# A change to a kernel

A Trainium2 kernel in Tile for eight cores. Each change is traced through the code before it is run; then its result is given, and at the end why.

## The inputs

From the reference program:

~~~python
kernel_name = 'mk_prb_d2_jaxref_r8_a4b85e'
~~~

The reference program's inputs, by name, type and shape, before any split over the cores:

~~~text
L0_attn_x: bfloat16 [32, 256, 128]
L0_attn_Wq: bfloat16 [128, 128]
L0_attn_Wk: bfloat16 [128, 128]
L0_attn_Wv: bfloat16 [128, 128]
L0_attn_Wo: bfloat16 [128, 128]
L0_attn_bo: bfloat16 [128]
L0_ffn_W_qkv: bfloat16 [128, 384]
L0_ffn_b_qkv: bfloat16 [384]
L0_ffn_W_gate: bfloat16 [128, 8]
L0_ffn_b_gate: bfloat16 [8]
L0_ffn_W_experts: bfloat16 [8, 128, 128]
L0_ffn_b_experts: bfloat16 [8, 128]
L1_attn_w_qkv: bfloat16 [384, 128]
L1_attn_w_out: bfloat16 [128, 128]
L1_ffn_w_gate: bfloat16 [352, 128]
L1_ffn_w_up: bfloat16 [352, 128]
L1_ffn_w_down: bfloat16 [128, 352]
~~~

## The kernel

This version passes the check below.

~~~python
import numpy as np
from concourse import mybir
import concourse.bass as bass
from concourse.masks import make_identity
F32 = mybir.dt.float32
F16 = mybir.dt.float16
BF = mybir.dt.bfloat16
I32 = mybir.dt.int32
A = mybir.AluOpType
AF = mybir.ActivationFunctionType
AX = mybir.AxisListType
HA, HK, HB, HG, HD = 8.30552932, 1.00422505, -0.36296846, 0.32713824, -1.89198251
FS = 2.0 ** 15
LN_FS = float(np.log(FS))
FMAX = float(FS * (1 - np.arccos(0.999) / np.pi) ** 16)
FMIN = float(FS * (1 - np.arccos(-0.999) / np.pi) ** 16)
GUARD = 1e-5
SLIM = 9.0
W8 = ("core_a", "core_b", "hbm")
def input_shard_spec():
    return {"L0_attn_x": (W8, None, None)}
def kernel(tc, ins, outs):
    nc = tc.nc
    V, S, P, T, SY = nc.vector, nc.scalar, nc.gpsimd, nc.tensor, nc.sync
    out = outs[0]
    from contextlib import ExitStack
    with ExitStack() as st:
        cst = st.enter_context(tc.tile_pool(name="cst", bufs=1))
        wk = st.enter_context(tc.tile_pool(name="wk", bufs=2))
        sc = st.enter_context(tc.tile_pool(name="sc", bufs=2, space=bass.MemoryType.PSUM))
        pop = st.enter_context(tc.tile_pool(name="pop", bufs=2, space=bass.MemoryType.PSUM))
        ms = st.enter_context(tc.tile_pool(name="ms", bufs=2, space=bass.MemoryType.PSUM))
        def ctile(shape, dt, name):
            return cst.tile(shape, dt, name=name)
        def SCT():
            return sc.tile([128, 1024], F32, name="sct")
        def MST(dt=F32):
            return ms.tile([128, 512 if dt == F32 else 1024], dt, name="mst")
        x = ctile([128, 4, 2, 128], BF, "x")
        xin = ins["L0_attn_x"]
        wqkv = ctile([128, 384], BF, "wqkv")
        wsq = ctile([128, 4, 128], BF, "wsq")
        bq = ctile([128, 2], BF, "bq")
        brow = ctile([1, 128 + 8 + 256], BF, "brow")
        wgate = ctile([128, 8], BF, "wgate")
        wexp = ctile([128, 8, 128], BF, "wexp")
        bexp = ctile([8, 128], BF, "bexp")
        w1 = ctile([128, 3, 128], BF, "w1")
        w1o = ctile([128, 128], BF, "w1o")
        wf = ctile([128, 1120], BF, "wf")
        V.memset(wf[:], 0.0)
        SY.dma_start(out=x[:, 0], in_=xin[0].rearrange("(p t) d -> p t d", t=2))
        S.dma_start(out=wqkv[:], in_=ins["L0_ffn_W_qkv"][:, :])
        SY.dma_start(out=bq[:], in_=ins["L0_ffn_b_qkv"][0:256].rearrange("(a p) -> p a", p=128))
        SY.dma_start(out=x[:, 1], in_=xin[1].rearrange("(p t) d -> p t d", t=2))
        SY.dma_start(out=brow[:, 0:128], in_=ins["L0_ffn_b_qkv"][256:384].rearrange("(o n) -> o n", o=1))
        for i, n in enumerate(("L0_attn_Wq", "L0_attn_Wk", "L0_attn_Wv", "L0_attn_Wo")):
            (P, SY)[i % 2].dma_start(out=wsq[:, i], in_=ins[n][:, :])
        for b in (2, 3):
            SY.dma_start(out=x[:, b], in_=xin[b].rearrange("(p t) d -> p t d", t=2))
        SY.dma_start(out=wgate[:], in_=ins["L0_ffn_W_gate"][:, :])
        SY.dma_start(out=brow[:, 128:136], in_=ins["L0_ffn_b_gate"][:].rearrange("(o n) -> o n", o=1))
        for c in (136, 264):
            SY.dma_start(out=brow[:, c:c + 128], in_=ins["L0_attn_bo"][:].rearrange("(o n) -> o n", o=1))
        SY.dma_start(out=wexp[:], in_=ins["L0_ffn_W_experts"][:, :, :].rearrange("e d f -> d e f"))
        P.dma_start(out=bexp[:], in_=ins["L0_ffn_b_experts"][:, :])
        ET = mybir.EngineType
        LE = "natural_log_exp_and_others"
        order = st.enter_context(ExitStack())
        order.enter_context(tc.manual_schedule(engines={ET.Activation, ET.DVE, ET.PE}))
        S.preload_act_table_set(LE)
        idf = ctile([128, 128], F32, "idf")
        make_identity(nc, idf[:])
        P.dma_start(out=w1[:], in_=ins["L1_attn_w_qkv"][:, :].rearrange("(a p) d -> p a d", p=128))
        P.dma_start(out=w1o[:], in_=ins["L1_attn_w_out"][:, :])
        for i, n in enumerate(("L1_ffn_w_gate", "L1_ffn_w_up")):
            P.dma_start(out=wf[:, 384 * i:384 * i + 256].rearrange("p (a d) -> p a d", a=2),
                         in_=ins[n][0:256, :].rearrange("(a p) d -> p a d", p=128))
            P.dma_start(out=wf[0:96, 384 * i + 256:384 * i + 384], in_=ins[n][256:352, :])
        P.dma_start(out=wf[:, 768:1120], in_=ins["L1_ffn_w_down"][:, :])
        id16 = ctile([128, 128], F16, "id16")
        V.tensor_copy(id16[:], idf[:])
        idb = ctile([128, 128], BF, "idb")
        V.tensor_copy(idb[:], idf[:])
        eps5 = ctile([128, 1], F32, "eps5")
        V.memset(eps5[:], 1e-5)
        def ln_stats(src, tagp):
            n = len(src)
            bs = wk.tile([128, n, 6], F32, name="bs" + tagp)
            mv = wk.tile([128, n, 2], F32, name="mv" + tagp)
            for i in range(n):
                V.bn_stats(bs[:, i], src[i])
            for i in range(n):
                V.bn_aggr(mv[:, i], bs[:, i])
            return mv
        sqb = ctile([128, 1], F32, "sqb")
        V.memset(sqb[:], 0.5 + GUARD)
        hkb = ctile([128, 1], F32, "hkb")
        V.memset(hkb[:], HK)
        hgb = ctile([128, 1], F32, "hgb")
        V.memset(hgb[:], HG + LN_FS)
        xnT = ctile([128, 8, 128], F16, "xnT")
        xnL = ctile([128, 8, 128], F16, "xnL")
        kst = ctile([96, 2, 4, 256], F16, "kst")
        qst = ctile([96, 4, 2, 4, 256], F16, "qst")
        ks = ctile([128, 4, 256], F16, "ks")
        qs = ctile([128, 4, 4, 256], F16, "qs")
        vv = ctile([128, 8, 2, 16, 9], F16, "vv")
        P.memset(vv[:, :, :, :, 8:9], 1.0)
        bqs = ctile([128, 2], F32, "bqs")
        V.tensor_copy(bqs[:], bq[:])
        V.tensor_scalar(bqs[:, 0:1], bqs[:, 0:1], float(8 ** -0.5), None, A.mult)
        hs = ctile([128, 16], BF, "hs")
        hsf = ctile([128, 16], F32, "hsf")
        V.tensor_reduce(hsf[:], idf[:].rearrange("p (h d) -> p h d", d=8), AX.X, A.add)
        V.tensor_copy(hs[:], hsf[:])
        qkm = ctile([16, 4, 2], F32, "qkm")
        xhs = {}
        def a0(b):
            xs = [x[:, b, 0], x[:, b, 1]]
            mv = ln_stats(xs, "a")
            rs = wk.tile([128, 2], F32, name="rsa")
            S.activation(rs[:], mv[:, :, 1], AF.Ln, bias=eps5[:], scale=1.0)
            S.activation(rs[:], rs[:], AF.Exp, scale=-0.5)
            xhs[b] = mv, rs
        a0(0)
        idL = ctile([128, 128], F16, "idL")
        V.tensor_scalar(idL[:], idf[:], HA / HB, None, A.mult)
        idU = ctile([128, 128], F16, "idU")
        V.tensor_scalar(idU[:], idf[:], HD / HB, None, A.mult)
        one16 = ctile([16, 128], BF, "one16")
        V.memset(one16[:], 1.0)
        nhalf = ctile([128, 2], F32, "nhalf")
        P.memset(nhalf[:], -0.5)
        mk = ctile([128, 4], F32, "mk")
        V.tensor_reduce(mk[:], idf[:].rearrange("p (g j d) -> p j g d", g=4, j=4), AX.XY, A.add)
        ones = ctile([1, 128], F16, "ones")
        V.memset(ones[:], 1.0)
        def a1(b):
            xs = [x[:, b, 0], x[:, b, 1]]
            mv, rs = xhs[b]
            xh = wk.tile([128, 2, 2, 128], F16, name="xh", tag="xh")
            for i in range(2):
                V.tensor_scalar(xh[:, 0, i], xs[i], mv[:, i, 0:1], rs[:, i:i + 1], A.subtract, A.mult)
            xhs[b] = xh, mv, rs
        def a1l(b):
            E = V if b == 0 else P
            xs = [x[:, b, 0], x[:, b, 1]]
            xh, mv, rs = xhs[b]
            xf = wk.tile([128, 2, 128], F32, name="xf", tag="D")
            for i in range(2):
                E.tensor_scalar(xf[:, i], xs[i], mv[:, i, 0:1], rs[:, i:i + 1], A.subtract, A.mult)
            E.tensor_tensor(xh[:, 1], xf[:], xh[:, 0], A.subtract)
        def a2(b, parts=(0, 1)):
            xh = xhs[b][0]
            for hl in parts:
                dst = (xnT, xnL)[hl]
                pt = MST(F16)
                for i in range(2):
                    T.transpose(pt[:, 128 * i:][:, 0:128], xh[:, hl, i], id16[:])
                V.tensor_copy(dst[:, 2 * b:2 * b + 2].rearrange("p i t -> p (i t)"), pt[:, 0:256])
        qes_ = cst.tile([128, 1120], F16, name="qes", tag="wq")
        qes = qes_[:, 0:1024].rearrange("p (b t) -> p b t", b=4)
        def b0(b):
            pq = MST()
            rhs = xnT[:, 2 * b:2 * b + 2].rearrange("p t d -> p (t d)")
            T.matmul(pq[:, 0:256], wqkv[:, 0:128], rhs, start=True, stop=True)
            T.matmul(pq[:, 256:512], wqkv[:, 128:256], rhs, start=True, stop=True)
            qe = qes[:, b]
            V.tensor_scalar(qe, pq[:, 0:256], float(8 ** -0.5), bqs[:, 0:1], A.mult, A.add)
            V.tensor_scalar(ks[:, b], pq[:, 256:512], bqs[:, 1:2], None, A.add)
            for j in range(4):
                (V if b < 2 else P).tensor_scalar(qs[:, j, b], qe, mk[:, j:j + 1], None, A.mult)
        pvs = {}
        def bvm(b):
            pv_ = MST()
            for t in range(2):
                T.matmul(pv_[:, 256 * t:256 * t + 256], xnT[:, 2 * b + t], wvv[:], start=True, stop=False)
                T.matmul(pv_[:, 256 * t + 128:256 * t + 256], ones[:], brow[:, 0:128], start=False, stop=True)
            pvs[b] = pv_
        def bvc(b):
            dst = vv[:, 2 * b:2 * b + 2, :, :, 0:8].rearrange("p t a h d -> p (t a) h d")
            src = pvs[b][:].rearrange("p (ta h d) -> p ta h d", h=16, d=8)
            if b == 0:
                V.tensor_copy(dst, src)
            else:
                S.copy(dst, src)
        def b1(b):
            sq2 = wk.tile([128, 2, 256], BF, name="sq2", tag="E")
            P.tensor_tensor(sq2[:, 0], qes[:, b], qes[:, b], A.mult)
            P.tensor_tensor(sq2[:, 1], ks[:, b], ks[:, b], A.mult)
            sq2s[b] = sq2
        def b2(b):
            pn = MST()
            T.matmul(pn[0:16, :], hs[:], sq2s[b][:].rearrange("p a t -> p (a t)"), start=True, stop=True)
            V.tensor_reduce(qkm[:, b], pn[0:16, :].rearrange("p (a t) -> p a t", a=2), AX.X, A.max)
        sq2s = {}
        pqs, h16s, pts = {}, {}, {}
        def c0(b):
            pq = MST()
            for t in range(2):
                T.matmul(pq[:, 256 * t:256 * t + 256], xnT[:, 2 * b + t], wT[:, 0:2].rearrange("p a d -> p (a d)"), start=True, stop=False)
                T.matmul(pq[:, 256 * t:256 * t + 256], xnL[:, 2 * b + t], wT[:, 0:2].rearrange("p a d -> p (a d)"), start=False, stop=True)
            pqs[b] = pq
        def c1(b):
            pq = pqs[b]
            sq = wk.tile([128, 512], F32, name="sq", tag="A")
            S.activation(sq[:], pq[:], AF.Square)
            n2 = wk.tile([128, 64], F32, name="n2")
            V.tensor_reduce(n2[:], sq[:].rearrange("p (h d) -> p h d", d=8), AX.X, A.add)
            V.tensor_scalar(n2[:], n2[:], 1e-12, None, A.max)
            pqs[b] = (pq, n2)
        def c2(b):
            pq, n2 = pqs[b]
            S.activation(n2[:], n2[:], AF.Ln)
            S.activation(n2[:], n2[:], AF.Exp, scale=-0.5)
            qh = wk.tile([128, 64, 8], F32, name="qh", tag="Q", bufs=1)
            V.tensor_tensor(qh[:], pq[:].rearrange("p (h d) -> p h d", d=8), n2[:].unsqueeze(2).broadcast_to([128, 64, 8]), A.mult)
            h16 = wk.tile([128, 2, 2, 4, 3, 32], F16, name="h16", tag="C")
            qf = qh[:].rearrange("p (t a g h) d -> p t a g (h d)", t=2, a=2, g=4)
            for a in range(2):
                for t in range(2):
                    V.tensor_copy(h16[:, t, a, :, 0], qf[:, t, a])
                    P.tensor_copy(h16[:, t, a, :, 2 - a], h16[:, t, a, :, 0])
                    V.tensor_tensor(h16[:, t, a, :, 1 + a], qf[:, t, a], h16[:, t, a, :, 0], A.subtract)
            h16s[b] = h16
        def c3(b):
            h16, pts[b] = h16s[b], []
            for a in range(2):
                pt = MST(F16)
                for g in range(4):
                    for t in range(2):
                        T.transpose(pt[0:96, 256 * g + 128 * t:][:, 0:128], h16[:, t, a, g].rearrange("p c r -> p (c r)"), id16[:])
                pts[b].append(pt)
        def c4(b):
            qt = wk.tile([96, 1024], F16, name="qt", tag="u16")
            S.copy(qt[:], pts[b][0][0:96, :])
            V.tensor_copy(kst[:, b % 2].rearrange("p g t -> p (g t)"), pts[b][1][0:96, :])
            for j in range(4):
                V.tensor_scalar(qst[:, j, b % 2].rearrange("p g t -> p (g t)"), qt[:], mk[0:96, j:j + 1], None, A.mult)
        u = ctile([128, 2, 8, 1024], F32, "u")
        heads = [(g0 + e, j) for j in range(4) for g0 in (0, 2) for e in range(2)]
        epsd = float(1e-6 * FS)
        sc128 = float(128 ** -0.5)
        x1s = ctile([128, 2, 2, 128], F32, "x1s")
        xTs = ctile([128, 2, 512], F16, "xTs")
        tvs = ctile([128, 2, 512], F16, "tvs")
        pTs = ctile([128, 2, 512], F16, "pTs")
        MG = 1.5 * 2.0 ** 22
        def quant(src, dst, n, tg, cut, tie=None):
            am = wk.tile([128, n], F32, name="am" + tg)
            V.tensor_reduce(am[:], src, AX.X, A.max, apply_absolute_value=True)
            sl = wk.tile([128, n], F32, name="sl" + tg)
            V.tensor_scalar(sl[:], am[:], 1.0 / 6.0, 1e-12, A.mult, A.max)
            iv = wk.tile([128, n], F32, name="iv" + tg)
            V.reciprocal(iv[:], sl[:])
            if tie is not None:
                V.tensor_scalar(iv[:], iv[:], tie, None, A.mult)
            y = wk.tile([128, n, 16], F32, name="y" + tg)
            cc = wk.tile([128, n, 16], F32, name="cc" + tg)
            parts = [(V, slice(0, cut))] if cut else []
            if cut < n:
                parts.insert(0, (P, slice(cut, n)))
            bc = lambda t, r: t[:, r].unsqueeze(2).broadcast_to([128, r.stop - r.start, 16])
            for E, r in parts:
                E.tensor_tensor(y[:, r], src[:, r], bc(iv, r), A.mult)
            for E, r in parts:
                V.tensor_scalar(cc[:, r].bitcast(I32), y[:, r].bitcast(I32), 0x7F800000, None, A.bitwise_and)
                V.tensor_scalar(cc[:, r], cc[:, r], 1.0, MG, A.max, A.mult)
                E.tensor_tensor(y[:, r], y[:, r], cc[:, r], A.add)
                E.tensor_tensor(y[:, r], y[:, r], cc[:, r], A.subtract)
                E.tensor_tensor(dst[:, r], y[:, r], bc(sl, r), A.mult)
        cm = ctile([128, 2, 256], BF, "cm")
        P.memset(cm[:], 0.0)
        for t in range(2):
            P.affine_select(out=cm[:, t].rearrange("p (s k) -> p s k", s=2), in_=cm[:, t].rearrange("p (s k) -> p s k", s=2),
                            compare_op=A.is_ge, fill=-1e30, base=t, pattern=[[-1, 2], [-2, 128]], channel_multiplier=2)
        os16 = ctile([128, 8, 128], F16, "os16")
        def hook(h, k):
            for f in h.get(k, ()):
                f()
        def cscore(pst, ui, b, first):
            for kt in range(2):
                for e in range(2):
                    g, j = heads[2 * ui + e]
                    T.matmul(pst[:, 512 * e + 256 * kt:][:, 0:256], kst[:, b % 2, g, 128 * kt:128 * kt + 128], qst[:, j, b % 2, g],
                             start=first, stop=first)
        def sqrt_pass(b, hooks={}):
            def score(ui):
                pst = SCT()
                cscore(pst, ui, b, True)
                return pst
            nxt = score(0)
            for ui in range(8):
                pst = nxt
                if ui < 7:
                    nxt = score(ui + 1)
                S.activation(u[:, b % 2, ui], pst[:], AF.Sqrt, bias=sqb[:], scale=-0.5)
                hook(hooks, ui)
        def pv(po, b, a, ui, Pt):
            for e in range(2):
                g, j = heads[2 * ui + e]
                h = 4 * g + j
                for t in range(2):
                    for kt in range(2):
                        T.matmul(po[:, t, h], Pt[:, 512 * e + 256 * kt + 128 * t:][:, 0:128], vv[:, 2 * b + kt, a, h],
                                 start=(kt == 0), stop=(kt == 1))
        def soft(b, hooks={}):
            po = pop.tile([128, 2, 16, 9], F32, name="po")
            def score(ui):
                pst = SCT()
                for kt in range(2):
                    for e in range(2):
                        g, j = heads[2 * ui + e]
                        r = slice(32 * g, 32 * g + 32)
                        T.matmul(pst[:, 512 * e + 256 * kt:][:, 0:256], ks[r, b, 128 * kt:128 * kt + 128], qs[r, j, b],
                                 start=True, stop=True, tile_position=(32 * g, 0))
                return pst
            nxt, prev = score(0), None
            for ui in range(8):
                pst = nxt
                if ui < 7:
                    nxt = score(ui + 1)
                p4 = wk.tile([128, 1024], F16, name="p4", tag="B")
                S.activation(p4[:], pst[:], AF.Exp)
                if prev is not None:
                    pv(po, b, 1, ui - 1, prev)
                prev = p4
                hook(hooks, ui)
            return po, prev
        def soft_end(b, pp):
            po, p4 = pp
            pv(po, b, 1, 7, p4)
            rd = wk.tile([128, 2, 16], F32, name="rds")
            V.reciprocal(rd[:], po[:, :, :, 8])
            for t in range(2):
                V.tensor_tensor(os16[:, 2 * b + t].rearrange("p (h d) -> p h d", d=8), po[:, t, :, 0:8], rd[:, t].unsqueeze(2).broadcast_to([128, 16, 8]), A.mult)
        def cos_ln(b, ui):
            uu = u[:, b % 2, ui]
            u16 = wk.tile([128, 1024], F16, name="u16", tag="u16")
            P.tensor_copy(u16[:], uu)
            L = wk.tile([128, 1024], F16, name="L", tag="A")
            S.activation(L[:], uu, AF.Ln, bias=hkb[:], scale=-1.0)
            return u16, L
        def cos_score(b, ui, ul):
            u16, L = ul
            pst = SCT()
            for e in range(2):
                T.matmul(pst[:, 512 * e:512 * e + 512], idU[:], u16[:, 512 * e:512 * e + 512], start=True, stop=False)
            cscore(pst, ui, b, False)
            for e in range(2):
                T.matmul(pst[:, 512 * e:512 * e + 512], idL[:], L[:, 512 * e:512 * e + 512], start=False, stop=True)
            return pst
        def cos(b, hooks={}, first=None, ahead=False):
            po = pop.tile([128, 2, 16, 9], F32, name="po")
            nxt, prev = first or cos_score(b, 0, cos_ln(b, 0)), None
            for ui in range(8):
                pst, follow = nxt, ui < 7 or ahead
                nb, nu = (b, ui + 1) if ui < 7 else (b + 1, 0)
                if follow:
                    ul = cos_ln(nb, nu)
                p4 = wk.tile([128, 1024], F16, name="p4", tag="B")
                S.activation(p4[:], pst[:], AF.Exp, bias=hgb[:], scale=HB)
                V.tensor_scalar(p4[:], p4[:], FMIN, FMAX, A.max, A.min)
                nxt = cos_score(nb, nu, ul) if follow else None
                if prev is not None:
                    pv(po, b, 0, ui - 1, prev)
                prev = p4
                hook(hooks, ui)
            return (po, prev), nxt
        ls = {}
        def cos_end(b, pp):
            po, p4 = pp
            pv(po, b, 0, 7, p4)
            ocs = []
            for t in range(2):
                rd = wk.tile([128, 16], F32, name="rd")
                V.tensor_scalar(rd[:], po[:, t, :, 8], epsd, None, A.add)
                V.reciprocal(rd[:], rd[:])
                oc = wk.tile([128, 16, 8], F16, name="oc")
                V.tensor_tensor(oc[:], po[:, t, :, 0:8], rd[:].unsqueeze(2).broadcast_to([128, 16, 8]), A.mult)
                ocs.append(oc)
            ls[b] = ocs
        def copy(b):
            return S.copy if b >= 3 else V.tensor_copy
        pxs = {}
        def sA(b):
            px = MST()
            p = px[:, 0:256]
            T.matmul(p, ones[:], brow[:, 136:392], start=True, stop=False)
            T.matmul(p, idb[:], x[:, b].rearrange("p t d -> p (t d)"), start=False, stop=False)
            T.matmul(p, id16[:], os16[:, 2 * b:2 * b + 2].rearrange("p t d -> p (t d)"), start=False, stop=False)
            for e in range(8):
                T.matmul(p, id16[:], ysc[:, 2 * b:2 * b + 2, e], start=False, stop=False)
            for t in range(2):
                T.matmul(px[:, 128 * t:128 * t + 128], cT[:, 2 * b + t], bexp[:], start=False, stop=False)
            pxs[b] = px
        def s0(b):
            px = pxs[b]
            pt = MST(F16)
            for t in range(2):
                T.transpose(pt[:, 128 * t:128 * t + 128], ls[b][t][:].rearrange("p h d -> p (h d)"), id16[:])
            oT = wk.tile([128, 2, 128], F16, name="oT")
            copy(b)(oT[:].rearrange("p t d -> p (t d)"), pt[:, 0:256])
            for t in range(2):
                T.matmul(px[:, 128 * t:128 * t + 128], oT[:, t], wT[:, 3], start=False, stop=t == 1)
            x1 = x1s[:, b % 2]
            V.tensor_copy(x1, px[:, 0:256].rearrange("p (t d) -> p t d", t=2))
            mv = ln_stats([x1[:, 0], x1[:, 1]], "b")
            rs = wk.tile([128, 2], F32, name="rsb")
            P.tensor_scalar(rs[:], mv[:, :, 1], 1e-5, None, A.add)
            P.tensor_tensor(rs[:], rs[:], nhalf[:, 0:2], A.pow)
            x2 = wk.tile([128, 2, 128], F32, name="x2", tag="D")
            x216 = wk.tile([128, 2, 128], F16, name="x216")
            for t in range(2):
                V.tensor_scalar(x2[:, t], x1[:, t], mv[:, t, 0:1], rs[:, t:t + 1], A.subtract, A.mult)
            copy(b)(x216[:], x2[:])
            xq = wk.tile([128, 2, 128], F16, name="xq")
            quant(x2[:].rearrange("p t (n s) -> p (t n) s", s=16), xq[:].rearrange("p t (n s) -> p (t n) s", s=16), 16, "x", 16)
            ls[b] = x216, xq
        def s2(b):
            x216, xq = ls[b]
            pt = MST(F16)
            for t in range(2):
                T.transpose(pt[:, 256 + 128 * t:256 + 128 * t + 128], xq[:, t], id16[:])
                T.transpose(pt[:, 128 * t:128 * t + 128], x216[:, t], id16[:])
            copy(b)(xTs[:, b % 2], pt[:, 0:512])
        def s3(b):
            xT = xTs[:, b % 2]
            pa = MST()
            T.matmul(pa[:, 0:256], Gm[:], xT[:, 0:256], start=True, stop=True)
            for t in range(2):
                T.matmul(pa[:, 256 + 128 * t:256 + 128 * t + 128], xT[:, 128 * t:128 * t + 128], Wvo[:], start=True, stop=True)
            copy(b)(tvs[:, b % 2], pa[:])
        pSs = {}
        def s4(b):
            xT, tv = xTs[:, b % 2], tvs[:, b % 2]
            pS = MST()
            for t in range(2):
                T.matmul(pS[:, 256 * t:256 * t + 256], tv[:, 128 * t:128 * t + 128], xT[:, 0:256], start=True, stop=False)
                T.matmul(pS[:, 256 * t:256 * t + 256], idb[:], cm[:, t], start=False, stop=True)
            nm = wk.tile([128, 2], F32, name="nm")
            V.tensor_reduce(nm[:], pS[:].rearrange("p (t k) -> p t k", t=2), AX.X, A.max)
            V.tensor_scalar(nm[:], nm[:], -sc128, None, A.mult)
            pSs[b] = (pS, nm)
        def s5(b):
            pS, nm = pSs[b]
            rsum = wk.tile([128, 2], F32, name="rsum")
            pr = wk.tile([128, 2, 256], F16, name="pr", tag="E")
            for t in range(2):
                S.activation(pr[:, t], pS[:, 256 * t:256 * t + 256], AF.Exp, bias=nm[:, t:t + 1], scale=sc128, accum_out=rsum[:, t:t + 1])
            V.reciprocal(rsum[:], rsum[:])
            dg = wk.tile([128, 2, 128], F16, name="dg", bufs=1)
            for t in range(2):
                V.tensor_scalar(dg[:, t], id16[:], rsum[:, t:t + 1], None, A.mult)
            pSs[b] = pr, dg
        def s6(b):
            pr, dg = pSs[b]
            pp = MST()
            for t in range(2):
                for kt in range(2):
                    T.matmul(pp[:, 256 * t + 128 * kt:][:, 0:128], pr[:, t, 128 * kt:128 * kt + 128], dg[:, t], start=True, stop=True)
            copy(b + 1)(pTs[:, b % 2], pp[:])
        hhs = ctile([128, 2, 2, 352], F32, "hhs")
        gus, hqs, hTs = {}, {}, {}
        def f0(b, t):
            xT = xTs[:, b % 2]
            pst = SCT()
            T.matmul(pst[:, 0:352], xT[:, 256 + 128 * t:256 + 128 * t + 128], wgu[:, 0], start=True, stop=True)
            T.matmul(pst[:, 512:864], xT[:, 256 + 128 * t:256 + 128 * t + 128], wgu[:, 1], start=True, stop=True)
            gus[b, t] = pst
        def f1(b, t, cut):
            pst, hh = gus[b, t], hhs[:, b % 2, t]
            S.activation(hh, pst[:, 0:352], AF.Silu)
            V.tensor_tensor(hh, hh, pst[:, 512:864], A.mult)
            hq = wk.tile([128, 352], F16, name="hq", bufs=3)
            quant(hh.rearrange("p (n s) -> p n s", s=16), hq[:].rearrange("p (n s) -> p n s", s=16), 22, "h", cut)
            hqs[b, t] = hq
        def f2(b, t):
            hq = hqs[b, t]
            pt = MST(F16)
            for a in range(3):
                n = 128 if a < 2 else 96
                T.transpose(pt[0:n, 128 * a:128 * a + 128], hq[:, 128 * a:128 * a + n], id16[:])
            hT = wk.tile([128, 3, 128], F16, name="hT")
            copy(b + 1)(hT[:, 0:2], pt[:, 0:256].rearrange("p (a t) -> p a t", a=2))
            copy(b + 1)(hT[0:96, 2], pt[0:96, 256:384])
            hTs[b, t] = hT
        def f3(b, t):
            tv, pT, hT = tvs[:, b % 2], pTs[:, b % 2], hTs[b, t]
            pf = MST()
            for kt in range(2):
                T.matmul(pf[:, 0:128], pT[:, 256 * t + 128 * kt:][:, 0:128], tv[:, 256 + 128 * kt:256 + 128 * kt + 128], start=(kt == 0), stop=False)
            for a in range(3):
                n = 128 if a < 2 else 96
                T.matmul(pf[:, 0:128], hT[0:n, a], wdn[0:n, a], start=False, stop=(a == 2))
            V.tensor_tensor(res[:, b, t], pf[:, 0:128], x1s[:, b % 2, t], A.add)
        def fix(i):
            return V.copy_predicated(os16[:, i], flag[:].broadcast_to([128, 128]), oslow[:, i])
        def moe(i):
            for h in range(2):
                pm = MST()
                T.matmul(pm[:], xnT[:, i], wexp[:, 4 * h:4 * h + 4].rearrange("p e f -> p (e f)"), start=True, stop=True)
                V.tensor_tensor(ysc[:, i, 4 * h:4 * h + 4], pm[:].rearrange("p (e f) -> p e f", e=4), cb[:, i, 4 * h:4 * h + 4].unsqueeze(2).broadcast_to([128, 4, 128]), A.mult)
        ysc = cst.tile([128, 8, 8, 128], F16, name="ysc", tag="big")
        lg = ctile([128, 8, 8], F32, "lg")
        m8 = ctile([128, 8, 8], F32, "m8")
        rp = ctile([128, 8, 8], F32, "rp")
        ex = ctile([128, 8, 8], F32, "ex")
        gs = ctile([128, 8], F32, "gs")
        ix = ctile([128, 8, 8], mybir.dt.uint32, "ix")
        ixf = ctile([128, 8, 8], F32, "ixf")
        io = ctile([128, 8], F32, "io")
        rp2 = ctile([128, 8, 8], F32, "rp2")
        cb = ctile([128, 8, 8], F32, "cb")
        cb16 = ctile([128, 8, 8], F16, "cb16")
        cT = ctile([8, 8, 128], F16, "cT")
        flag = ctile([128, 1], I32, "flag")
        vi = ctile([16, 2], F32, "vi")
        vb = ctile([16, 1], BF, "vb")
        oslow = cst.tile([128, 8, 128], F16, name="oslow", tag="rs")
        Gm = ctile([128, 128], F16, "Gm")
        Wvo = ctile([128, 128], F16, "Wvo")
        w1oT = ctile([128, 128], BF, "w1oT")
        wgu = ctile([128, 2, 352], F16, "wgu")
        wdn = ctile([128, 3, 128], F16, "wdn")
        def gate0():
            pg = MST()
            for i in range(8):
                T.matmul(pg[:, 8 * i:8 * i + 8], xnT[:, i], wgate[:], start=True, stop=False)
                T.matmul(pg[:, 8 * i:8 * i + 8], xnL[:, i], wgate[:], start=False, stop=False)
                T.matmul(pg[:, 8 * i:8 * i + 8], ones[:], brow[:, 128:136], start=False, stop=True)
            V.tensor_copy(lg[:].rearrange("p i e -> p (i e)"), pg[:, 0:64])
            for i in range(8):
                V.max(m8[:, i], lg[:, i])
            V.tensor_tensor(ex[:], lg[:], m8[:, :, 0:1].broadcast_to([128, 8, 8]), A.subtract)
        def gate1():
            S.activation(ex[:], ex[:], AF.Exp)
            V.tensor_reduce(gs[:], ex[:], AX.X, A.add)
            V.reciprocal(gs[:], gs[:])
            for i in range(8):
                V.max_index(ix[:, i], m8[:, i], lg[:, i])
            V.tensor_copy(ixf[:], ix[:])
            P.iota(io[:], pattern=[[1, 8]], base=0, channel_multiplier=0, allow_small_or_imprecise_dtypes=True)
            iob = io[:].unsqueeze(1).broadcast_to([128, 8, 8])
            V.tensor_tensor(rp[:], ixf[:, :, 0:1].broadcast_to([128, 8, 8]), iob, A.is_equal)
            V.tensor_tensor(rp2[:], ixf[:, :, 1:2].broadcast_to([128, 8, 8]), iob, A.is_equal)
            V.tensor_tensor(rp[:], rp[:], rp2[:], A.add)
            V.tensor_tensor(ex[:], ex[:], rp[:], A.mult)
            V.tensor_tensor(cb[:], ex[:], gs[:].unsqueeze(2).broadcast_to([128, 8, 8]), A.mult)
            V.tensor_copy(cb16[:], cb[:])
        def gate2():
            pt = MST(F16)
            for i in range(8):
                T.transpose(pt[0:8, 128 * i:128 * i + 128], cb16[:, i], id16[:])
            V.tensor_copy(cT[:].rearrange("p i t -> p (i t)"), pt[0:8, :])
        def flagm():
            V.tensor_reduce(vi[:], qkm[:].rearrange("p b a -> p a b"), AX.X, A.max)
            V.tensor_tensor(vi[:, 0:1], vi[:, 0:1], vi[:, 1:2], A.mult)
            V.tensor_scalar(vb[:], vi[:, 0:1], SLIM ** 2, None, A.is_gt)
            pn = MST()
            T.matmul(pn[:, 0:1], one16[:], vb[:], start=True, stop=True)
            V.tensor_copy(flag[:], pn[:, 0:1])
            P.memset(oslow[:], 0.0)
        def l1w():
            pt = MST(BF)
            T.transpose(pt[:, 0:128], w1o[:], idb[:])
            V.tensor_copy(w1oT[:], pt[:, 0:128])
            pt = MST()
            T.matmul(pt[:, 0:128], w1[:, 0], w1[:, 1], start=True, stop=True)
            T.matmul(pt[:, 128:256], w1[:, 2], w1oT[:], start=True, stop=True)
            V.tensor_copy(Gm[:], pt[:, 0:128])
            V.tensor_copy(Wvo[:], pt[:, 128:256])
        def wq4():
            for c0, n in ((0, 24), (384, 24), (768, 22)):
                quant(wf[:, c0:c0 + 16 * n].rearrange("p (n s) -> p n s", s=16), wfq[:, c0:c0 + 16 * n].rearrange("p (n s) -> p n s", s=16), n, "h", 0, tie=1.0 - 2.0 ** -20)
        def wq4t():
            for i in range(2):
                pt = MST(F16)
                for a in range(3):
                    n = 128 if a < 2 else 96
                    T.transpose(pt[:, 128 * a:128 * a + n], wfq[0:n, 384 * i + 128 * a:384 * i + 128 * a + 128], id16[0:n, 0:n])
                V.tensor_copy(wgu[:, i], pt[:, 0:352])
            pt = MST(F16)
            for a in range(3):
                n = 128 if a < 2 else 96
                T.transpose(pt[0:n, 128 * a:128 * a + 128], wfq[:, 768 + 128 * a:768 + 128 * a + n], id16[:])
            V.tensor_copy(wdn[:, 0:2], pt[:, 0:256])
            V.tensor_copy(wdn[0:96, 2], pt[0:96, 256:384])
        def hk(*fs):
            return {k: [(lambda f=f, a=a: f(*a)) for f, *a in v] for k, v in fs}
        a1(0)
        a2(0, (0,))
        b0(0)
        wT = ctile([128, 4, 128], BF, "wT")
        pt = MST(BF)
        for i in range(4):
            T.transpose(pt[:, 128 * i:128 * i + 128], wsq[:, i], idb[:])
        V.tensor_copy(wT[:], pt[:, 0:512])
        wvv = ctile([128, 256], BF, "wvv")
        V.tensor_copy(wvv[:, 0:128], wT[:, 2])
        V.tensor_copy(wvv[:, 128:256], wqkv[:, 256:384])
        bvm(0)
        bvc(0)
        order.close()
        order.enter_context(tc.manual_schedule(engines={ET.Activation, ET.PE}))
        pp = soft(0, hk((0, [(a0, 1), (a1l, 0)]), (1, [(a1, 1), (a2, 0, (1,))]), (2, [(c0, 0), (a1l, 1), (a2, 1, (0,))]), (3, [(c1, 0), (b0, 1), (a0, 2)]),
                        (4, [(bvm, 1), (a1, 2)]), (5, [(c2, 0), (bvc, 1), (a1l, 2)]), (6, [(a2, 1, (1,)), (a2, 2, (0,)), (a0, 3)])))
        pp = soft(1, hk((0, [(soft_end, 0, pp), (c3, 0), (a1, 3)]), (1, [(c4, 0), (b0, 2), (a1l, 3)]), (2, [(c0, 1), (bvm, 2)]), (3, [(c1, 1), (bvc, 2), (a2, 2, (1,))]),
                        (4, [(a2, 3, (0,))]), (5, [(c2, 1), (b0, 3)]), (6, [(bvm, 3)]), (7, [(bvc, 3), (a2, 3, (1,))])))
        pp = soft(2, hk((0, [(soft_end, 1, pp), (c3, 1)]), (1, [(c4, 1)]), (3, [(gate0,)]), (6, [(gate1,)])))
        pp = soft(3, hk((0, [(soft_end, 2, pp)]), (1, [(b1, 0)]), (2, [(gate2,)]), (3, [(b1, 1)]), (4, [(l1w,)])))
        sqrt_pass(0, hk((0, [(soft_end, 3, pp), (moe, 0)]), (1, [(b2, 0), (b1, 2)]), (2, [(moe, 1)]), (3, [(b2, 1), (b1, 3)]), (4, [(moe, 2)]), (5, [(b2, 2)]), (6, [(moe, 3)]), (7, [(b2, 3)])))
        sqrt_pass(1, hk((0, [(moe, 4)]), (1, [(flagm,)]), (2, [(moe, 5)]), (4, [(moe, 6)]), (6, [(moe, 7)])))
        fv = nc.values_load(flag[0:1, 0:1], engines={ET.PE, ET.Activation, ET.DVE}, min_val=0, max_val=16)
        with tc.If(fv > 0):
            for i in range(8):
                b, t = i // 2, i % 2
                for g in range(4):
                    r = slice(32 * g, 32 * g + 32)
                    pst = SCT()
                    for j in range(4):
                        T.matmul(pst[:, 256 * j:256 * j + 256], qs[r, j, b, 128 * t:128 * t + 128], ks[r, b], start=True, stop=True, tile_position=(32 * g, 0))
                    nm4 = wk.tile([128, 4], F32, name="nm4")
                    V.tensor_reduce(nm4[:], pst[:].rearrange("p (j k) -> p j k", j=4), AX.X, A.max)
                    V.tensor_scalar(nm4[:], nm4[:], -1.0, None, A.mult)
                    pe_ = wk.tile([128, 1024], F16, name="pe_", tag="B")
                    for j in range(4):
                        S.activation(pe_[:, 256 * j:256 * j + 256], pst[:, 256 * j:256 * j + 256], AF.Exp, bias=nm4[:, j:j + 1])
                    pt = MST(F16)
                    for c in range(8):
                        T.transpose(pt[:, 128 * c:128 * c + 128], pe_[:, 128 * c:128 * c + 128], id16[:])
                    pTt = wk.tile([128, 1024], F16, name="pTt", tag="A")
                    V.tensor_copy(pTt[:], pt[:])
                    pf = MST()
                    for j in range(4):
                        for kt in range(2):
                            T.matmul(pf[:, 9 * j:9 * j + 9], pTt[:, 256 * j + 128 * kt:][:, 0:128], vv[:, 2 * b + kt, 1, 4 * g + j], start=kt == 0, stop=kt == 1)
                    o4 = wk.tile([128, 4, 9], F32, name="o4")
                    V.tensor_copy(o4[:].rearrange("p j d -> p (j d)"), pf[:, 0:36])
                    r4 = wk.tile([128, 4], F32, name="r4")
                    V.reciprocal(r4[:], o4[:, :, 8])
                    V.tensor_tensor(oslow[:, i, 32 * g:32 * g + 32].rearrange("p (j d) -> p j d", j=4), o4[:, :, 0:8], r4[:].unsqueeze(2).broadcast_to([128, 4, 8]), A.mult)
        S.preload_act_table_set(LE)
        pp, nx = cos(0, hk((0, [(c0, 2)]), (1, [(c1, 2)]), (2, [(c2, 2)]), (3, [(c0, 3)]), (4, [(c1, 3)]), (5, [(c2, 3)]), (7, [(c3, 2)])), ahead=True)
        c4(2)
        for i in range(8):
            last = fix(i)
        res = cst.tile([128, 4, 2, 128], BF, name="res", tag="rs")
        wfq = cst.tile([128, 1120], F16, name="wfq", tag="wq")
        with tc.issue_after(last.ins):
            wq4()
        pp, nx = cos(1, hk((0, [(cos_end, 0, pp), (sA, 0)]), (1, [(s0, 0)]), (3, [(wq4t,)]), (5, [(s2, 0)]), (6, [(s3, 0)]), (7, [(c3, 3)])), first=nx)
        c4(3)
        sqrt_pass(2, hk((0, [(cos_end, 1, pp), (sA, 1)]), (2, [(s0, 1)])))
        sqrt_pass(3, hk((1, [(s2, 1)]), (3, [(s3, 1)]), (6, [(f0, 0, 0)])))
        f0(0, 1)
        f1(0, 0, 0)
        f0(1, 0)
        f1(0, 1, 0)
        f0(1, 1)
        f1(1, 0, 22)
        f1(1, 1, 0)
        S.preload_act_table_set(LE)
        pp, nx = cos(2, hk((0, [(s4, 0)]), (1, [(s4, 1)]), (2, [(s5, 0)]), (3, [(s5, 1), (s6, 0)]), (4, [(s6, 1), (f2, 0, 0)]), (5, [(f3, 0, 0), (f2, 1, 0)]),
                              (6, [(f3, 1, 0), (f2, 0, 1)]), (7, [(f3, 0, 1), (sA, 2)])), ahead=True)
        pp, nx = cos(3, hk((0, [(cos_end, 2, pp)]), (1, [(s0, 2)]), (2, [(f2, 1, 1)]), (3, [(f3, 1, 1)]), (5, [(s2, 2)]), (6, [(s3, 2)]), (7, [(sA, 3)])), first=nx)
        cos_end(3, pp)
        f0(2, 0)
        f0(2, 1)
        f1(2, 0, 0)
        f1(2, 1, 0)
        with tc.high_priority(offset=100):
            s0(3)
            s2(3)
            f0(3, 0)
            f0(3, 1)
            f1(3, 0, 15)
            f1(3, 1, 15)
        s3(3)
        s4(2)
        s5(2)
        s6(2)
        s4(3)
        s5(3)
        f2(2, 0)
        f3(2, 0)
        f2(2, 1)
        f3(2, 1)
        s6(3)
        f2(3, 0)
        f3(3, 0)
        f2(3, 1)
        f3(3, 1)
        order.close()
        every = cst.tile([128, 4, 8, 256], BF, name="every", tag="big")
        with tc.collective(replica_groups=[list(range(8))], shared_outs=[every[:, b] for b in range(4)], sems=4) as cc:
            for b in range(4):
                cc.remote_dma_broadcast_einops(every[:, b], res[:, b].rearrange("p t d -> p (t d)"), remote_sem=cc.sems[b], repeat="R p f -> S p R f")
                cc.wait_inc(cc.sems[b], 16, acquire=[every[:, b]])
        for b in range(4):
            SY.dma_start(out=out[:, :, :].rearrange("(r b) (p t) d -> p b r (t d)", b=4, t=2)[:, b], in_=every[:, b])
~~~

## The check

Each version is built for the chip and then run in the instruction-level simulator with its race detector on. The run must end, and the outputs must be finite and agree with the reference within bounds. A version can fail by a data race, a semaphore race, a deadlock, NaN or inf, wrong values, a read of memory that it has not written, or a refusal by the build. The simulator fills memory that was never written with NaN and refuses most reads of bytes that still belong to an earlier tile. Tile gives a tile its slot at its first write; tiles of one tag take their slots in the order in which the code first writes them, while other ready work may be reordered; a deadlock over slots is found when the kernel is built.

## Change 1, to the kernel above

~~~diff
--- before.py
+++ after.py
@@ -34,6 +34,10 @@
             return cst.tile(shape, dt, name=name)
         def SCT():
             return sc.tile([128, 1024], F32, name="sct")
+        def POT():
+            return pop.tile([128, 512], F32, name="po")
+        def POV():
+            return POT()[:, 0:288].rearrange("p (t h d) -> p t h d", t=2, h=16)
         def MST(dt=F32):
             return ms.tile([128, 512 if dt == F32 else 1024], dt, name="mst")
         x = ctile([128, 4, 2, 128], BF, "x")
@@ -247,13 +251,25 @@
         tvs = ctile([128, 2, 512], F16, "tvs")
         pTs = ctile([128, 2, 512], F16, "pTs")
         MG = 1.5 * 2.0 ** 22
-        def quant(src, dst, n, tg, cut, tie=None):
+        def run(*gens):
+            gens = list(gens)
+            while gens:
+                gens = [g for g in gens if next(g, 1) is None]
+        def adv(g, n):
+            for _ in range(n):
+                next(g, 1)
+        def quant(*a, **k):
+            run(quantg(*a, **k))
+        def quantg(src, dst, n, tg, cut, tie=None):
             am = wk.tile([128, n], F32, name="am" + tg)
             V.tensor_reduce(am[:], src, AX.X, A.max, apply_absolute_value=True)
+            yield
             sl = wk.tile([128, n], F32, name="sl" + tg)
             V.tensor_scalar(sl[:], am[:], 1.0 / 6.0, 1e-12, A.mult, A.max)
+            yield
             iv = wk.tile([128, n], F32, name="iv" + tg)
             V.reciprocal(iv[:], sl[:])
+            yield
             if tie is not None:
                 V.tensor_scalar(iv[:], iv[:], tie, None, A.mult)
             y = wk.tile([128, n, 16], F32, name="y" + tg)
@@ -264,12 +280,21 @@
             bc = lambda t, r: t[:, r].unsqueeze(2).broadcast_to([128, r.stop - r.start, 16])
             for E, r in parts:
                 E.tensor_tensor(y[:, r], src[:, r], bc(iv, r), A.mult)
+            yield
             for E, r in parts:
                 V.tensor_scalar(cc[:, r].bitcast(I32), y[:, r].bitcast(I32), 0x7F800000, None, A.bitwise_and)
+                yield
                 V.tensor_scalar(cc[:, r], cc[:, r], 1.0, MG, A.max, A.mult)
+                yield
                 E.tensor_tensor(y[:, r], y[:, r], cc[:, r], A.add)
+                if E is V:
+                    yield
                 E.tensor_tensor(y[:, r], y[:, r], cc[:, r], A.subtract)
+                if E is V:
+                    yield
                 E.tensor_tensor(dst[:, r], y[:, r], bc(sl, r), A.mult)
+                if E is V:
+                    yield
         cm = ctile([128, 2, 256], BF, "cm")
         P.memset(cm[:], 0.0)
         for t in range(2):
@@ -306,7 +331,7 @@
                         T.matmul(po[:, t, h], Pt[:, 512 * e + 256 * kt + 128 * t:][:, 0:128], vv[:, 2 * b + kt, a, h],
                                  start=(kt == 0), stop=(kt == 1))
         def soft(b, hooks={}):
-            po = pop.tile([128, 2, 16, 9], F32, name="po")
+            po = POV()
             def score(ui):
                 pst = SCT()
                 for kt in range(2):
@@ -352,7 +377,7 @@
                 T.matmul(pst[:, 512 * e:512 * e + 512], idL[:], L[:, 512 * e:512 * e + 512], start=False, stop=True)
             return pst
         def cos(b, hooks={}, first=None, ahead=False):
-            po = pop.tile([128, 2, 16, 9], F32, name="po")
+            po = POV()
             nxt, prev = first or cos_score(b, 0, cos_ln(b, 0)), None
             for ui in range(8):
                 pst, follow = nxt, ui < 7 or ahead
@@ -372,13 +397,13 @@
         def cos_end(b, pp):
             po, p4 = pp
             pv(po, b, 0, 7, p4)
+            rd = wk.tile([128, 2, 16], F32, name="rds")
+            V.tensor_scalar(rd[:], po[:, :, :, 8], epsd, None, A.add)
+            V.reciprocal(rd[:], rd[:])
             ocs = []
             for t in range(2):
-                rd = wk.tile([128, 16], F32, name="rd")
-                V.tensor_scalar(rd[:], po[:, t, :, 8], epsd, None, A.add)
-                V.reciprocal(rd[:], rd[:])
                 oc = wk.tile([128, 16, 8], F16, name="oc")
-                V.tensor_tensor(oc[:], po[:, t, :, 0:8], rd[:].unsqueeze(2).broadcast_to([128, 16, 8]), A.mult)
+                V.tensor_tensor(oc[:], po[:, t, :, 0:8], rd[:, t].unsqueeze(2).broadcast_to([128, 16, 8]), A.mult)
                 ocs.append(oc)
             ls[b] = ocs
         def copy(b):
@@ -396,6 +421,9 @@
                 T.matmul(px[:, 128 * t:128 * t + 128], cT[:, 2 * b + t], bexp[:], start=False, stop=False)
             pxs[b] = px
         def s0(b):
+            s0a(b)
+            run(s0b(b))
+        def s0a(b):
             px = pxs[b]
             pt = MST(F16)
             for t in range(2):
@@ -404,20 +432,25 @@
             copy(b)(oT[:].rearrange("p t d -> p (t d)"), pt[:, 0:256])
             for t in range(2):
                 T.matmul(px[:, 128 * t:128 * t + 128], oT[:, t], wT[:, 3], start=False, stop=t == 1)
+        def s0b(b):
+            px = pxs[b]
             x1 = x1s[:, b % 2]
             V.tensor_copy(x1, px[:, 0:256].rearrange("p (t d) -> p t d", t=2))
+            yield
             mv = ln_stats([x1[:, 0], x1[:, 1]], "b")
+            yield
             rs = wk.tile([128, 2], F32, name="rsb")
-            P.tensor_scalar(rs[:], mv[:, :, 1], 1e-5, None, A.add)
-            P.tensor_tensor(rs[:], rs[:], nhalf[:, 0:2], A.pow)
+            P.tensor_scalar(rs[:], mv[:, :, 1], 1e-5, -0.5, A.add, A.pow)
+            yield
             x2 = wk.tile([128, 2, 128], F32, name="x2", tag="D")
             x216 = wk.tile([128, 2, 128], F16, name="x216")
             for t in range(2):
                 V.tensor_scalar(x2[:, t], x1[:, t], mv[:, t, 0:1], rs[:, t:t + 1], A.subtract, A.mult)
+            yield
             copy(b)(x216[:], x2[:])
             xq = wk.tile([128, 2, 128], F16, name="xq")
-            quant(x2[:].rearrange("p t (n s) -> p (t n) s", s=16), xq[:].rearrange("p t (n s) -> p (t n) s", s=16), 16, "x", 16)
             ls[b] = x216, xq
+            yield from quantg(x2[:].rearrange("p t (n s) -> p (t n) s", s=16), xq[:].rearrange("p t (n s) -> p (t n) s", s=16), 16, "x", 16)
         def s2(b):
             x216, xq = ls[b]
             pt = MST(F16)
@@ -463,19 +496,35 @@
             copy(b + 1)(pTs[:, b % 2], pp[:])
         hhs = ctile([128, 2, 2, 352], F32, "hhs")
         gus, hqs, hTs = {}, {}, {}
-        def f0(b, t):
+        def f0(b, t, narrow=False):
             xT = xTs[:, b % 2]
-            pst = SCT()
-            T.matmul(pst[:, 0:352], xT[:, 256 + 128 * t:256 + 128 * t + 128], wgu[:, 0], start=True, stop=True)
-            T.matmul(pst[:, 512:864], xT[:, 256 + 128 * t:256 + 128 * t + 128], wgu[:, 1], start=True, stop=True)
-            gus[b, t] = pst
+            if narrow:
+                gu = POT()[:, 0:352], MST()[:, 0:352]
+            else:
+                pst = SCT()
+                gu = pst[:, 0:352], pst[:, 512:864]
+            for i in range(2):
+                T.matmul(gu[i], xT[:, 256 + 128 * t:256 + 128 * t + 128], wgu[:, i], start=True, stop=True)
+            gus[b, t] = gu
         def f1(b, t, cut):
-            pst, hh = gus[b, t], hhs[:, b % 2, t]
-            S.activation(hh, pst[:, 0:352], AF.Silu)
-            V.tensor_tensor(hh, hh, pst[:, 512:864], A.mult)
+            run(f1g(b, t, cut))
+        def f1g(b, t, cut):
+            (g, u_), hh = gus[b, t], hhs[:, b % 2, t]
+            if b == 3:
+                S.activation(hh, g, AF.Silu)
+                yield
+            else:
+                S.activation(hh, g, AF.Exp, scale=-1.0)
+                yield
+                P.tensor_scalar(hh, hh, 1.0, -1.0, A.add, A.pow)
+                yield
+                V.tensor_tensor(hh, hh, g, A.mult)
+                yield
+            V.tensor_tensor(hh, hh, u_, A.mult)
+            yield
             hq = wk.tile([128, 352], F16, name="hq", bufs=3)
-            quant(hh.rearrange("p (n s) -> p n s", s=16), hq[:].rearrange("p (n s) -> p n s", s=16), 22, "h", cut)
             hqs[b, t] = hq
+            yield from quantg(hh.rearrange("p (n s) -> p n s", s=16), hq[:].rearrange("p (n s) -> p n s", s=16), 22, "h", cut)
         def f2(b, t):
             hq = hqs[b, t]
             pt = MST(F16)
@@ -654,6 +703,7 @@
         c4(3)
         sqrt_pass(2, hk((0, [(cos_end, 1, pp), (sA, 1)]), (2, [(s0, 1)])))
         sqrt_pass(3, hk((1, [(s2, 1)]), (3, [(s3, 1)]), (6, [(f0, 0, 0)])))
+        S.preload_act_table_set(LE)
         f0(0, 1)
         f1(0, 0, 0)
         f0(1, 0)
@@ -661,32 +711,38 @@
         f0(1, 1)
         f1(1, 0, 22)
         f1(1, 1, 0)
-        S.preload_act_table_set(LE)
         pp, nx = cos(2, hk((0, [(s4, 0)]), (1, [(s4, 1)]), (2, [(s5, 0)]), (3, [(s5, 1), (s6, 0)]), (4, [(s6, 1), (f2, 0, 0)]), (5, [(f3, 0, 0), (f2, 1, 0)]),
                               (6, [(f3, 1, 0), (f2, 0, 1)]), (7, [(f3, 0, 1), (sA, 2)])), ahead=True)
-        pp, nx = cos(3, hk((0, [(cos_end, 2, pp)]), (1, [(s0, 2)]), (2, [(f2, 1, 1)]), (3, [(f3, 1, 1)]), (5, [(s2, 2)]), (6, [(s3, 2)]), (7, [(sA, 3)])), first=nx)
+        pp, nx = cos(3, hk((0, [(cos_end, 2, pp)]), (1, [(s0, 2)]), (2, [(f2, 1, 1)]), (3, [(f3, 1, 1)]), (5, [(s2, 2)]),
+                           (6, [(f0, 2, 0, True), (f1, 2, 0, 0), (s3, 2)]), (7, [(f0, 2, 1, True)])), first=nx)
+        order.close()
+        order.enter_context(tc.manual_schedule(engines={ET.Activation, ET.DVE, ET.PE}))
         cos_end(3, pp)
-        f0(2, 0)
-        f0(2, 1)
-        f1(2, 0, 0)
-        f1(2, 1, 0)
-        with tc.high_priority(offset=100):
-            s0(3)
-            s2(3)
-            f0(3, 0)
-            f0(3, 1)
-            f1(3, 0, 15)
-            f1(3, 1, 15)
-        s3(3)
+        sA(3)
+        g = f1g(2, 1, 0)
+        adv(g, 1)
+        s0a(3)
+        adv(g, 6)
         s4(2)
         s5(2)
+        S.preload_act_table_set("silu_and_others")
+        run(s0b(3), g)
+        f2(2, 0)
         s6(2)
+        f2(2, 1)
+        s2(3)
+        f0(3, 0)
+        f0(3, 1)
+        f3(2, 0)
+        f3(2, 1)
+        s3(3)
         s4(3)
+        g0, g1 = f1g(3, 0, 15), f1g(3, 1, 15)
+        adv(g0, 1)
+        adv(g1, 1)
+        S.preload_act_table_set(LE)
+        run(g0, g1)
         s5(3)
-        f2(2, 0)
-        f3(2, 0)
-        f2(2, 1)
-        f3(2, 1)
         s6(3)
         f2(3, 0)
         f3(3, 0)
~~~

### Trace

1. Hunks, in order.
   - `POT`/`POV`: the `pop` tile becomes [128,512] F32, viewed as 2×16×9.
   - `quant` becomes the generator `quantg`, with `run` and `adv`.
   - `soft` and `cos` take `POV()`.
   - `cos_end` computes one reciprocal in tag `rds`; tag `rd` goes.
   - `s0` splits into `s0a` and `s0b`; two Pool ops become one add/pow.
   - `f0` gains `narrow` (`POT` plus `MST`).
   - `f1g` replaces Silu by Exp, Pool pow and a multiply, except for b=3.
   - The LE preload moves ahead of `f0(0, 1)`.
   - `cos(3)` gets `f0`/`f1` hooks and loses `sA(3)`.
   - The tail is reordered, with DVE in manual order and two more table preloads.

2. PSUM space. `sc` holds 2×4096 B per partition, which is 4 banks. `pop` holds 2×2048 B, 2 banks; `ms` 2×2048 B, 2 banks. That totals 8 of 8. The old `po` was 288×4=1152 B, padded to a bank already, so the total stands. 2·16·9=288 matches the slice, and `po[:, t, h]` is still 9 contiguous floats.

3. Generators. `next(g, 1) is None` keeps a generator that yielded None and drops one that returned the default 1. `quant` drains completely, so `wq4` with `tie` runs as before. In `s0b`, `ls[b] = x216, xq` is set before the `yield from`. `s0a(3)` read `ls[3][t]` earlier, while it still held the `ocs` list, so the name is right at each read.

4. `cos_end`: `rd` is [128,2,16], the same shape and tag as in `soft_end`. `rd[:, t]` unsqueezed and broadcast to 16×8 matches `po[:, t, :, 0:8]`. Each DVE op has one PSUM tensor input.

5. `P.tensor_scalar(rs[:], mv[:, :, 1], 1e-5, -0.5, A.add, A.pow)`: SBUF in and out, two immediates, computing (var+1e-5)^-0.5, which equals the old pair. The Pool already ran `A.pow` as a tensor op; the Trainium skill does not say whether pow is allowed with an immediate. Pool sees no PSUM here.

6. `f1g` for b<3. `S.activation(hh, g, AF.Exp, scale=-1.0)` reads PSUM into SBUF; `P.tensor_scalar(hh, hh, 1.0, -1.0, A.add, A.pow)` gives 1/(1+e^-g) in SBUF; the two V multiplies each have one PSUM input. The product is g·sigmoid(g)·u, the Silu gate. Overflow needs g below about -88; g comes from layer-normalised rows and FP4-scaled weights, so that is remote. Rounding differs only at the last bits before quantisation.

7. Does `pop` rotation hold in `cos(3)`? Before it, po(2) is held until hook 0 (`cos_end, 2`). po(3) is first written at ui=1 by `pv(..., 0, ...)`. Hook 6 `f0(2,0,True)` takes po(2)'s slot, and `f1(2,0,0)` in the same hook reads it with Exp and a V multiply. Hook 7 `f0(2,1,True)` takes that slot after those reads. po(3) stays until `cos_end(3)`. PE waits at hook 7 on ACT Exp, then Pool, then DVE. The Exp precedes in ACT order and needs only hook 6's matmuls. No cycle.

8. `ms` at the same place: hook 5 `s2` pt is freed by its V copy (copy(2) is V); hook 6 takes u(2,0) and pa from `s3`; u(2,0) goes with V's `u_` multiply, pa with its V copy; hook 7's u(2,1) takes a freed slot. Each wait is on DVE work whose inputs are already issued.

9. Tail, third live `ms` tile? u(2,1) is held, `sA(3)` takes the other slot as px, and then `s0a(3)` asks `MST(F16)` for pt. Only V's `hh*u_`, traced later in `adv(g, 6)`, frees a slot. By engine: PE runs the px matmuls, then stalls on pt. ACT runs Exp(2,1) from `adv(g, 1)` first, then `S.copy` of oT, which stalls behind PE. Pool does the pow after Exp. DVE's queue after `cos_end(3)` has nothing from `s0a(3)` (copy(3) is ACT), so hh*g and hh*u_ run and free the slot. pt then proceeds. Had `adv(g, 1)` come after `s0a(3)`, ACT would have closed a ring; as written it does not.

10. Continue the count. `adv(g, 6)` covers pow, ×g, ×u, am, sl and iv. `s4(2)`'s pS takes pt's slot after the oT copy, px still living; its readers are V reduce and the two exps of `s5(2)`. px goes with `V.tensor_copy(x1, ...)` at the start of `s0b(3)`, whose PE input lies before `s4(2)` on PE. `f2(2,0)`, `s6(2)`, `f2(2,1)`, `s2(3)`, `f3`, `s3(3)` each take one and release it by ACT copy or V add. pS(3) is held alone until `s5(3)`.

11. Shared scratch in the tail. `run(g0, g1)` needs two sets of `amh, slh, ivh, yh, cch`; `wk` has bufs=2 and (2,1) finished in `run(s0b(3), g)`. First writes alternate g0, g1. `hq` has 3 slots; (3,1) needs (2,0)'s, read by `f2(2,0)` earlier. `hT` has 2; `f3(2,0)` and `f3(2,1)` precede `f2(3,0)`. `dg` has 1; `s6(2)` precedes `s5(3)`.

12. Parity buffers. `s0b(3)` writes `x1s[:,1]` after `f3(1,1)` at hook 3. `s2(3)` writes `xTs[:,1]` and `s3(3)` writes `tvs[:,1]`, whose b=1 readers ended in `cos(3)` hook 3. `f3(2, t)` reads `tvs[:,0]`, `pTs[:,0]`, `x1s[:,0]`, written by `s3(2)`, `s6(2)`, `s0(2)`. `hqs[2,1]` is complete when `f2(2,1)` runs.

13. Activation tables. LE now precedes the Exps of `f1` for b=0,1, after the last Sqrt. After `s5(2)` comes `"silu_and_others"`; until the next LE load ACT runs only copies and the two Silu calls in `adv(g0,1)`, `adv(g1,1)`. `s5(3)` follows the LE reload. The ScalarE page says the back end puts a load before every activation that needs one and that copy sits in every set, so a missing member costs time. That the named set exists is not shown in print.

14. `order.close()` followed by `enter_context` reuses the ExitStack exactly as the early part does. DVE joins the manual engines at that point; DVE's order in the tail was followed in steps 9 to 11 with no op waiting on a later one. SBUF loses tag `rd` and gains nothing.

15. Weighing. No fault followed to a failure. The riskiest new access is pt of `s0a(3)` with both `ms` slots occupied; it closes by `adv(g, 1)` placing Exp ahead on ACT while DVE alone carries `V.tensor_tensor(hh, hh, u_, A.mult)`. Left over are the set name and the Pool pow immediate, both refusals of the build if wrong. The forecast is a pass.

Verdict before the run: it passes the check (chance of passing: 79 in 100).

### Result

The version was refused by the build.

~~~text
AssertionError: tensor_scalar on nc.gpsimd: op0=add and op1=pow must each be one of bypass, add, subtract, mult, max, min, is_equal, is_gt, is_ge, is_le, is_lt, the Pool engine's TENSOR_SCALAR op set (neuron-cc: NCC_IXCG966 "Instruction engine check failed (Pool)"; a bit-vector op pair is a Vector-engine-only form there, NCC_IBIR766). not_equal and the bit-vector ops run on nc.vector.tensor_scalar; divide, pow, mod and abs_max on neither engine's tensor_scalar
~~~

## Trying a fix

The message refuses a `tensor_scalar` on `nc.gpsimd` with `op0=add` and `op1=pow`: `pow` is not in the Pool set, and neither engine's `tensor_scalar` takes it. The change wrote that pair twice, in `s0b` with 1e-5 and -0.5 and in `f1g` with 1.0 and -1.0. The message carries no operands, so it does not say which call stopped the build; both are illegal. Step 5 left this open, and step 6 took the second call as good. The passing kernel adds by `tensor_scalar` and raises by `P.tensor_tensor` with `nhalf`. A repair that keeps `pow` on Pool has to supply the exponent as a tensor in both places. `V.reciprocal` would also serve `f1g`, but the Pool form keeps that work off DVE, as the change intended, and leaves every `yield` where it was.

~~~diff
--- before.py
+++ after.py
@@ -137,4 +137,6 @@
         nhalf = ctile([128, 2], F32, "nhalf")
         P.memset(nhalf[:], -0.5)
+        neg1 = ctile([128, 1], F32, "neg1")
+        P.memset(neg1[:], -1.0)
         mk = ctile([128, 4], F32, "mk")
         V.tensor_reduce(mk[:], idf[:].rearrange("p (g j d) -> p j g d", g=4, j=4), AX.XY, A.add)
@@ -441,5 +443,6 @@
             yield
             rs = wk.tile([128, 2], F32, name="rsb")
-            P.tensor_scalar(rs[:], mv[:, :, 1], 1e-5, -0.5, A.add, A.pow)
+            P.tensor_scalar(rs[:], mv[:, :, 1], 1e-5, None, A.add)
+            P.tensor_tensor(rs[:], rs[:], nhalf[:, 0:2], A.pow)
             yield
             x2 = wk.tile([128, 2, 128], F32, name="x2", tag="D")
@@ -517,5 +520,6 @@
                 S.activation(hh, g, AF.Exp, scale=-1.0)
                 yield
-                P.tensor_scalar(hh, hh, 1.0, -1.0, A.add, A.pow)
+                P.tensor_scalar(hh, hh, 1.0, None, A.add)
+                P.tensor_tensor(hh, hh, neg1[:].broadcast_to([128, 352]), A.pow)
                 yield
                 V.tensor_tensor(hh, hh, g, A.mult)
~~~

Both refused pairs become an add and a tensor `pow`, the form the passing kernel already builds. The new `neg1` needs one small column, less than the dropped `rd` tag freed, and the generator steps counted by `adv(g, 6)` are unchanged. Left over are the broadcast exponent, the set name `silu_and_others`, and slot order in the rebuilt tail, which this early refusal may have hidden. The tail was followed without finding a ring, so a pass is likelier than not. Chance of passing: 72 in 100.

The patched version passed the check.

The pass confirms that Pool takes the two adds and both `pow` tensor ops, `neg1` broadcast included, and that no slot or race fault stood behind the refusal; the patched version was not run on a chip. The patch cures the fault for the check. It gives up the merge of two Pool instructions into one in `s0b` and splits the single Pool call in `f1g`. No hunk was tested alone.

## Why change 1 failed

The rule comes from the message: it fixes the ALU ops that a Pool `tensor_scalar` may carry, for each of its two op fields, and `pow` is outside that set. The set belongs to the instruction as well as to the engine.

Before the change the kernel kept to the rule because `pow` appeared only in the `P.tensor_tensor` of `s0`, with its exponent in the tile `nhalf`, while the instruction before it did no more than an add.

On a chip. The build refuses this version, so no program exists and nothing reaches a chip.

The trace in hindsight. Step 5 reached the right line and went past it: it left the immediate form open and moved on once the arithmetic equalled the old pair. Step 6 quoted the second call and checked only its memory and value. Step 15 kept the Pool `pow` immediate, beside the set name, as a refusal of the build "if wrong" and still forecast a pass. The patched version passed with the set name untouched, so that second doubt did not come true.

The assumption was that an op legal in `tensor_tensor` carries over to `tensor_scalar`. The printed code gave a warning: the kernel kept a separate tile, `nhalf`, filled with -0.5, only to feed `pow` as a tensor operand, and had no `pow` in any `tensor_scalar`. That hints at the rule without stating it.

Step 4 says that each DVE op in `cos_end` has one PSUM tensor input; `V.reciprocal(rd[:], rd[:])` has none, so the limit of one still holds.

To carry over. When a change puts an ALU op into a `tensor_scalar`, whether moved there from `tensor_tensor` or newly written, check that op against the set allowed for the new instruction on that engine. A constant tile kept only to feed one op is a sign that the immediate form may be refused.
